# A change to a kernel

A Trainium2 kernel in raw Bass. Each change is traced through the code before it is run; then its result is given, and at the end why.

## The inputs

From the reference program:

~~~python
kernel_name = 'mk_cond_seq_d1_seqx_r4_3995c1'
~~~

The reference program's inputs, by name, type and shape:

~~~text
x: float32 [8, 512, 256]
cond_2048: float32 [8, 512]
mask_BxS_ff1: float32 [8, 512]
L0_cond_norm_w: float32 [256]
L0_cond_norm_b: float32 [256]
L0_cond_q_w: float32 [256, 256]
L0_cond_q_b: float32 [256]
L0_cond_k_w: float32 [256, 256]
L0_cond_k_b: float32 [256]
L0_cond_v_w: float32 [256, 256]
L0_cond_v_b: float32 [256]
L0_cond_emb_w: float32 [512, 512]
L0_cond_emb_b: float32 [512]
L0_cond_sb_norm_w: float32 [256]
L0_cond_sb_norm_b: float32 [256]
L0_cond_out_w: float32 [256, 256]
L0_cond_out_b: float32 [256]
~~~

## The kernel

This version passes the check below. Parts that the changes do not touch are left out, as marked.

~~~python
from contextlib import ExitStack
import concourse.bass as bass
from concourse import mybir
F32 = mybir.dt.float32
BF16 = mybir.dt.bfloat16
ALU = mybir.AluOpType
ACT = mybir.ActivationFunctionType
AXIS_X = mybir.AxisListType.X
P = 128
B, T, D = 8, 512, 256
HEADS = 16
HD = D // HEADS
TE = 512
EPS = 1e-5
MASKED = 1000000.0
CH = T // P
KD = D // P
KE = TE // P
GH = 4
NG = HEADS // GH
GC = GH * HD
STEPS = NG * CH
UNITS = STEPS * GH
# ... lines 24 to 41 stand in the diff
    if kind == "cturn" and i == NG:
        return exists(b + 1)
    return exists(b + db)
def wait(engine, semaphore, count):
    if not isinstance(count, int) or count > 0:
        engine.wait_ge(semaphore, count)
def wait_apart(engine, met, semaphore, count):
    if not isinstance(count, int):
        engine.wait_ge(met, 1)
    wait(engine, semaphore, count)
def attention_layer(nc, x, cond, mask, norm_w, norm_b, q_w, q_b, k_w, k_b, v_w, v_b,
                    emb_w, emb_b, sb_w, sb_b, out_w, out_b, out):
    with ExitStack() as ctx:
        def sb(name, shape, dt=F32):
            return ctx.enter_context(nc.sbuf_tensor(name, shape, dt))
        def psum(name, shape, dt=F32):
            return ctx.enter_context(nc.psum_tensor(name, shape, dt))
        def sem(name):
            return ctx.enter_context(nc.semaphore(name))
        w_qk = sb("w_qk", [P, KD, NG, 2 * GC])
        w_v = sb("w_v", [P, KD, D])
        w_o = sb("w_o", [P, KD, D])
        w_e = sb("w_e", [P, KE, 2 * D])
        nw_col = sb("nw_col", [P, KD])
        nb_col = sb("nb_col", [P, KD])
        nb_wide = sb("nb_wide", [P, KD, P])
        sbw_col = sb("sbw_col", [P, KD])
        sbb_col = sb("sbb_col", [P, KD])
        eb_col = sb("eb_col", [P, 2 * KD])
        qkb_col = sb("qkb_col", [P, NG])
        vb_row = sb("vb_row", [P, D])
        ob_row = sb("ob_row", [P, D])
        ident = sb("ident", [P, P])
        exponent = sb("exponent", [P, CH])
        cond_in = sb("cond_in", [B, TE])
        cond_tanh = sb("cond_tanh", [B, TE])
        cond_silu = sb("cond_silu", [B, TE])
        cond_t = sb("cond_t", [P, KE, B])
        emb_t = sb("emb_t", [P, 2 * KD, B])
        mod_a = sb("mod_a", [P, 2, KD, B])
        mod_b = sb("mod_b", [P, 2, KD, B])
        mod_now = sb("mod_now", [P, 4, KD])
        mask_in = sb("mask_in", [B, T])
        mask_bias = sb("mask_bias", [B, T])
        mask_rest = sb("mask_rest", [B, 2, T])
        mask_parts = sb("mask_parts", [B, PARTS, T], BF16)
        mask_col = sb("mask_col", [P, CH, B])
        mask_now = sb("mask_now", [P, CH])
        x_in = sb("x_in", [P, CH, D])
        spacer = sb("spacer", [P, 1])
        x_stats = sb("x_stats", [P, CH, 6])
        x_mv = sb("x_mv", [P, CH, 2])
        x_negmean = sb("x_negmean", [P, CH])
        x_vareps = sb("x_vareps", [P, CH])
# ... lines 96 to 100 left out
        qk_parts = sb("qk_parts", [P, PARTS, T], BF16)
        q_rows = sb("q_rows", [P, NG, GH, T], BF16)
        k_rows = sb("k_rows", [P, NG, GH, T], BF16)
        negmax = sb("negmax", [P, 2, GH * CH])
# ... lines 105 to 107 left out
        v_rows = sb("v_rows", [P, CH, HEADS, VW])
        probs = sb("probs", [P, P_SLOTS, GH, T])
# ... lines 110 to 112 left out
        y_stats = sb("y_stats", [P, CH, 6])
        y_mv = sb("y_mv", [P, CH, 2])
        y_negmean = sb("y_negmean", [P, CH])
        y_vareps = sb("y_vareps", [P, CH])
        y_rstd = sb("y_rstd", [P, CH])
        y_norm = sb("y_norm", [P, CH, D])
        h_tanh = sb("h_tanh", [P, KD, T])
        h_lin = sb("h_lin", [P, KD, T])
        h_t = sb("h_t", [P, KD, T])
        x_res = sb("x_res", [P, CH, D])
        out_sb = sb("out_sb", [P, CH, D])
# ... lines 124 to 131 stand in the diff
        cond_loaded = sem("cond_loaded")
        mask_loaded = sem("mask_loaded")
        weights_loaded = sem("weights_loaded")
        mask_saved = sem("mask_saved")
        parts_saved = [sem(f"parts_saved{i}") for i in range(PARTS)]
        rows_filled = [sem(f"rows_filled{i}") for i in range(NG)]
# ... lines 138 to 144 stand in the diff
        mask_turned = sem("mask_turned")
        silu_ready = sem("silu_ready")
# ... lines 147 to 153 stand in the diff
        split_chain = sem("split_chain")
        setup_done = sem("setup_done")
# ... lines 156 to 158 left out
        turned = {k: sem(f"{k}_done") for k in ("proj", "yturn", "cturn", "xturn", "hturn", "outp", "vproj")}
        max_done = sem("max_done")
        exp_done = sem("exp_done")
# ... lines 162 to 169 left out
        v_ready = sem("v_ready")
        yt_ready = sem("yt_ready")
        recip_ready = sem("recip_ready")
        y_ready = sem("y_ready")
        bn_ready = sem("bn_ready")
        x_stat_ready = sem("x_stat_ready")
        x_rstd_ready = sem("x_rstd_ready")
        x_norm_ready = sem("x_norm_ready")
        y_stat_ready = sem("y_stat_ready")
        y_rstd_ready = sem("y_rstd_ready")
        y_norm_ready = sem("y_norm_ready")
        now_ready = sem("now_ready")
# ... lines 182 to 184 left out
        res_ready = sem("res_ready")
        out_ready = sem("out_ready")
        x_dram = x.rearrange("b (c p) f -> b p c f", p=P)
        out_dram = out.rearrange("b (c p) f -> b p c f", p=P)
        def batch_of(view, batch):
            return view[bass.ds(batch, 1)].rearrange("a p c f -> (a p) c f")
        def emptied(kind, i, batch):
            if kind == "proj":
                return part0_ready, NG * batch + i + 1
            if kind == "yturn":
                return y_ready, NG * batch + i + 1
            if kind == "cturn":
                return max_split, NG * batch + i + 1
# ... lines 198 to 205 stand in the diff
                if job_exists(kind, i, db, loop_b):
                    return emptied(kind, i, loop_b + db)
# ... lines 208 to 217 left out
        def _(pe):
            pe.wait_ge(weights_loaded, WEIGHT_DMAS * 16)
            pe.wait_ge(wide_ready, 1)
            for g in range(NG):
                for k in range(KD):
                    pe.matmul(st_ps[0][:, g:g + 1], w_qk[:, k, g, :], nb_col[:, k:k + 1],
                              start=(k == 0), stop=(k == KD - 1))
# ... lines 225 to 246 stand in the diff
                if not exists(mb):
                    return
# ... lines 249 to 257 stand in the diff
                    return
                g, c = t // CH, t % CH
# ... lines 260 to 269 stand in the diff
                if not exists(b):
                    return
                g, c = t // CH, t % CH
                if c == 0:
                    pe.wait_ge(v_ready, NG * b + g + 1)
                    wait(pe, yt_ready, NG * b + g)
                pe.wait_ge(exp_done, UNITS * b + GH * (t + 1))
                for h in range(GH):
                    mm = pe.matmul(pv_ps[VW * h:VW * (h + 1), :], v_rows[:, c, g * GH + h, :], probs[:, t % P_SLOTS, h, :],
# ... lines 279 to 288 stand in the diff
                if kind == "proj":
                    pe.wait_ge(xt_ready, KD * (d + 1))
                    for k in range(KD):
                        mm = pe.matmul(ps[:, :], w_qk[:, k, i, :], x_norm_t[:, k, :], start=(k == 0), stop=(k == KD - 1))
                elif kind == "vproj":
                    pe.wait_ge(xt_ready, KD * (d + 1))
                    for c in range(2):
                        tok = (2 * i + c) * P
                        for k in range(KD):
                            mm = pe.matmul(ps[:, c * D:(c + 1) * D], x_norm_t[:, k, tok:tok + P], w_v[:, k, :],
# ... lines 299 to 306 left out
                elif kind == "yturn":
                    pe.wait_ge(yt_ready, NG * d + i + 1)
                    for c in range(CH):
                        mm = pe.transpose(ps[:, c * P:(c + 1) * P], y_t[:, c * P:(c + 1) * P], ident[:, :])
                elif kind == "hturn":
                    pe.wait_ge(y_norm_ready, CH * (d + 1))
                    for c in range(CH):
                        mm = pe.transpose(ps[:, c * P:(c + 1) * P], y_norm[:, c, i * P:(i + 1) * P], ident[:, :])
                else:
                    pe.wait_ge(h_ready, KD * (d + 1))
                    for c in range(2):
                        tok = (2 * i + c) * P
                        for k in range(KD):
                            mm = pe.matmul(ps[:, c * D:(c + 1) * D], h_t[:, k, tok:tok + P], w_o[:, k, :],
                                           start=(k == 0), stop=(k == KD - 1))
# ... lines 322 to 345 stand in the diff
                u = GH * t + h
# ... lines 347 to 363 stand in the diff
                    act.wait_ge(turned["xturn"], KD * d + i + 1)
                    wait(act, turned["proj"], NG * d)
                    act.copy(x_norm_t[:, i, :], ps[:, :]).then_inc(xt_ready, 1)
                elif kind == "vproj":
                    act.wait_ge(turned["vproj"], 2 * d + i + 1)
# ... lines 369 to 387 left out
            def yt_copy(b, t):
                n = t // CH - 1
                b, g = (b, n) if n >= 0 else (b - 1, NG - 1)
                if not exists(b):
                    return
                act.wait_ge(pv_done, STEPS * b + CH * (g + 1))
                wait(act, turned["yturn"], NG * b + g)
                act.copy(y_t[:, :], pv_ps[:, :]).then_inc(yt_ready, 1)
# ... lines 396 to 457 stand in the diff
                if not exists(mb):
                    return
                g, c = step // CH, step % CH
# ... lines 461 to 471 stand in the diff
                    dve.bn_aggr(mv[:, c, :], raw[:, c, :]).then_inc(bn_ready, 1)
                dve.wait_ge(bn_ready, 2 * CH * (nth + 1))
# ... lines 474 to 483 stand in the diff
                    dve.wait_ge(max_filled[slot], 2 * 16 * (lap + 1))
                dve.tensor_copy(max_parts[:, i % 2, 0, :], ps[0:GH * CH, 0:P]).then_inc(split_chain, 1)
                dve.wait_ge(split_chain, n + 1)
# ... lines 487 to 496 stand in the diff
                    wait(dve, y_ready, NG * d + i)
                    dve.reciprocal(y_recip[:, :, :], by_head[:, :, :, HD]).then_inc(recip_ready, 1)
                    dve.wait_ge(recip_ready, NG * d + i + 1)
                    wait(dve, y_norm_ready, CH * d)
                    dve.tensor_tensor(y[:, :, i * GC:(i + 1) * GC].rearrange("p c (h l) -> p c h l", l=HD),
                                      by_head[:, :, :, 0:HD],
                                      y_recip[:, :, :].unsqueeze(3).broadcast_to((P, CH, GH, HD)),
                                      ALU.mult).then_inc(y_ready, 1)
                elif kind == "outp":
                    dve.wait_ge(turned["outp"], 2 * d + i + 1)
                    dve.wait_ge(res_ready, d + 1)
                    wait(dve, out_saved, 2 * 16 * d)
# ... lines 509 to 549 stand in the diff
                return sum(exists(i + 1) + exists(i - 1) for i in range(-1, b)) + (which if exists(b + 1) else 0)
            run(dve, body)
# ... lines 552 to 572 stand in the diff
            def take_rest(b, i, db):
                if not exists(b + db):
                    return
                n = NG * (b + db) + i
                pool.wait_ge(part0_ready, n + 1)
                wait(pool, part1_ready, n)
                wait(pool, part2_ready, n)
                pool.tensor_tensor(qk_rest[:, :], qk_full[:, :], qk_parts[:, 0, :], ALU.subtract).then_inc(rest_ready, 1)
            def take_part2(b, i, db):
                if not exists(b + db):
# ... lines 583 to 589 stand in the diff
                    return
                n = NG * b + g
                pool.wait_ge(v_plain_ready, 2 * (b + 1))
                wait(pool, v_ready, n)
                pool.tensor_tensor(v_biased[:, :, :], v_plain[:, :, g * GC:(g + 1) * GC],
                                   vb_row[:, g * GC:(g + 1) * GC].unsqueeze(1).broadcast_to((P, CH, GC)),
                                   ALU.add).then_inc(v_biased_ready, 1)
                pool.wait_ge(v_biased_ready, n + 1)
                wait(pool, pv_done, STEPS * (b - 1) + CH * (g + 1))
                pool.tensor_tensor(v_rows[:, :, g * GH:(g + 1) * GH, 0:HD],
                                   v_biased[:, :, :].rearrange("p c (h l) -> p c h l", l=HD),
# ... lines 601 to 617 stand in the diff
                    wait(pool, h_lin_ready, KD * (b - 1))
                    for n, src in enumerate((mod_a, mod_b)):
# ... lines 620 to 663 stand in the diff
                    return
# ... lines 665 to 679 stand in the diff
                for first, count in ((0, 3), (3, 2), (5, 1)):
                    sp.dma_start(q_rows[first * HD:(first + count) * HD, i, :, :].rearrange("p h t -> p (h t)"),
                                 q_src[0:count]).then_inc(rows_filled[i], 16)
            def body(b):
# ... lines 684 to 704 stand in the diff
        "L0_cond_sb_norm_w", "L0_cond_sb_norm_b", "L0_cond_out_w", "L0_cond_out_b"]
def kernel(**inputs):
# ... lines 707 to 712 left out
    for name in _INS:
        a = _np.ascontiguousarray(inputs[name])
        arrays[f"in_{name}"] = a
        args.append(nc.dram_tensor(f"in_{name}", a.shape, _mybir.dt.from_np(a.dtype), kind="ExternalInput").ap())
    args.append(nc.dram_tensor("out_0", (B, T, D), F32, kind="ExternalOutput").ap())
# ... lines 718 to 720 left out
~~~

## The check

Each version is built for the chip and then run in the instruction-level simulator with its race detector on. The run must end, and the outputs must be finite and agree with the reference within bounds. A version can fail by a data race, a semaphore race, a deadlock, NaN or inf, wrong values, a read of memory that it has not written, or a refusal by the build. The simulator fills memory that was never written with NaN and refuses most reads of bytes that still belong to an earlier tile.

## Change 1, to the kernel above

~~~diff
--- before.py
+++ after.py
@@ -24,18 +24,27 @@
 MAX_LEAD = 7
 P_SLOTS = 4
 ST_BANKS = 3
-MX_BANKS = 2
+MX_BANKS = 3
 PARTS = 3
 ROWS_PROD = 6 * HD
 ROWS_MASK = ROWS_PROD + PARTS
 ROWS_ALL = ROWS_MASK + 2
 VW = 32
+TWO_ONES = 1.0 + 0x3F80 / 2 ** 23
+MID, END = range(2)
 JOBS = [
-    (0, "proj", 3, 0), (1, "cturn", 1, 0), (1, "yturn", 3, -1), (3, "xturn", 0, 1), (3, "xturn", 1, 1),
-    (4, "proj", 0, 1), (5, "cturn", 2, 0), (5, "yturn", 0, 0), (6, "hturn", 0, -1), (7, "hturn", 1, -1),
-    (8, "proj", 1, 1), (9, "cturn", 3, 0), (9, "yturn", 1, 0), (10, "outp", 0, -1), (11, "outp", 1, -1),
-    (12, "proj", 2, 1), (13, "cturn", 4, 0), (13, "yturn", 2, 0), (14, "vproj", 0, 1), (15, "vproj", 1, 1),
+    (0, END, "proj", 3, 0), (1, MID, "cturn", 1, 0), (2, MID, "yturn", 3, -1), (3, MID, "xturn", 0, 1),
+    (3, END, "xturn", 1, 1), (4, END, "proj", 0, 1), (5, MID, "cturn", 2, 0), (5, END, "vproj", 0, 1),
+    (6, MID, "yturn", 0, 0), (6, END, "vproj", 1, 1), (7, MID, "hturn", 0, -1), (7, END, "hturn", 1, -1),
+    (8, END, "proj", 1, 1), (9, MID, "cturn", 3, 0), (10, MID, "yturn", 1, 0), (10, END, "outp", 0, -1),
+    (12, END, "proj", 2, 1), (13, MID, "cturn", 4, 0), (14, MID, "yturn", 2, 0), (14, END, "outp", 1, -1),
 ]
+def jobs_at(step, place):
+    return [n for n, j in enumerate(JOBS) if j[:2] == (step, place)]
+def bank_of(unit, banks):
+    return unit % banks if unit < UNITS - 1 else 1
+def bank_before(unit, banks):
+    return next(v for v in range(unit - 1, unit - UNITS, -1) if bank_of(v % UNITS, banks) == bank_of(unit, banks))
 def exists(batch):
     return not isinstance(batch, int) or 0 <= batch < B
 def job_exists(kind, i, db, b):
@@ -124,8 +133,8 @@
         st_ps = [psum(f"st_ps{i}", [P, T]) for i in range(ST_BANKS)]
         mx_ps = [psum(f"mx_ps{i}", [P, T]) for i in range(MX_BANKS)]
         pv_ps = psum("pv_ps", [P, T])
-        job_ps = [psum(f"job_ps{i}", [P, T]) for i in range(2)]
-        qk_dram = nc.dram_tensor("qk_dram", (NG, 2, PARTS, HD, GH, T), BF16, kind="Internal").ap()
+        job_ps = psum("job_ps", [P, T])
+        qk_dram = nc.dram_tensor("qk_dram", (NG, PARTS, HD, 2 * GH, T), BF16, kind="Internal").ap()
         mask_dram = nc.dram_tensor("mask_dram", (B, PARTS, T), BF16, kind="Internal").ap()
         x_loaded = sem("x_loaded")
         res_loaded = sem("res_loaded")
@@ -138,7 +147,8 @@
         max_filled = [sem(f"max_filled{i}") for i in range(NG)]
         out_saved = sem("out_saved")
         consts_ready = sem("consts_ready")
-        rows_preset = sem("rows_preset")
+        q_preset = sem("q_preset")
+        k_preset = sem("k_preset")
         wide_ready = sem("wide_ready")
         tanh_ready = sem("tanh_ready")
         bias_summed = sem("bias_summed")
@@ -147,7 +157,8 @@
         cond_turned = sem("cond_turned")
         cond_ready = sem("cond_ready")
         emb_ready = sem("emb_ready")
-        weights_ready = sem("weights_ready")
+        emb_loaded = sem("emb_loaded")
+        scaled = sem("scaled")
         maskp_ready = sem("maskp_ready")
         setup_chain = sem("setup_chain")
         pool_chain = sem("pool_chain")
@@ -198,8 +209,8 @@
             of = {"xturn": xt_ready, "vproj": v_plain_ready, "hturn": h_lin_ready, "outp": out_ready}[kind]
             return of, 2 * batch + i + 1
         def bank_freed(at, b):
-            for back in range(at - 2, at - 2 * len(JOBS), -2):
-                _, kind, i, db = JOBS[back % len(JOBS)]
+            for back in range(at - 1, at - 2 * len(JOBS), -1):
+                _, _, kind, i, db = JOBS[back % len(JOBS)]
                 loop_b = b + back // len(JOBS)
                 if isinstance(loop_b, int) and loop_b < -1:
                     return None
@@ -225,22 +236,25 @@
             for k in range(KD):
                 mm = pe.matmul(st_ps[1][:, 0:D], nb_wide[:, k, :], w_v[:, k, :], start=(k == 0), stop=(k == KD - 1))
             mm.then_inc(bias_summed, 1)
-            pe.wait_ge(consts_ready, 1)
-            pe.wait_ge(mask_loaded, 16)
-            for c in range(CH):
-                mm = pe.transpose(mx_ps[1][:, c * B:(c + 1) * B], mask_in[:, c * P:(c + 1) * P], ident[0:B, 0:B])
-            mm.then_inc(mask_turned, 1)
-            pe.wait_ge(silu_ready, 1)
-            for k in range(KE):
-                mm = pe.transpose(st_ps[2][:, k * B:(k + 1) * B], cond_silu[:, k * P:(k + 1) * P], ident[0:B, 0:B])
-            mm.then_inc(cond_turned, 1)
-            pe.wait_ge(cond_ready, 1)
-            for m in range(2 * KD):
+            pe.wait_ge(scaled, 1)
+            def embedding():
+                pe.wait_ge(mask_loaded, 16)
+                for c in range(CH):
+                    mm = pe.transpose(mx_ps[1][:, c * B:(c + 1) * B], mask_in[:, c * P:(c + 1) * P], ident[0:B, 0:B])
+                mm.then_inc(mask_turned, 1)
+                pe.wait_ge(silu_ready, 1)
                 for k in range(KE):
-                    mm = pe.matmul(mx_ps[0][:, m * B:(m + 1) * B], w_e[:, k, m * P:(m + 1) * P], cond_t[:, k, :],
-                                   start=(k == 0), stop=(k == KE - 1))
-            mm.then_inc(emb_ready, 1)
-            pe.wait_ge(setup_done, 1)
+                    mm = pe.transpose(st_ps[2][:, k * B:(k + 1) * B], cond_silu[:, k * P:(k + 1) * P],
+                                      ident[0:B, 0:B])
+                mm.then_inc(cond_turned, 1)
+                pe.wait_ge(cond_ready, 1)
+                pe.wait_ge(emb_loaded, EMB_DMAS * 16)
+                for m in range(2 * KD):
+                    for k in range(KE):
+                        mm = pe.matmul(mx_ps[0][:, m * B:(m + 1) * B], w_e[:, k, m * P:(m + 1) * P], cond_t[:, k, :],
+                                       start=(k == 0), stop=(k == KE - 1))
+                mm.then_inc(emb_ready, 1)
+                pe.wait_ge(setup_done, 1)
             def max_unit(b, t, h):
                 ahead = t + MAX_LEAD
                 mb, step = (b, ahead) if ahead < STEPS else (b + 1, ahead - STEPS)
@@ -249,9 +263,9 @@
                 g, c = step // CH, step % CH
                 if c == 0 and h == 0:
                     pe.wait_ge(rows_filled[g], ROW_DMAS * 16 * (mb + 1))
-                unit = UNITS * mb + GH * step + h
-                wait(pe, max_done, unit - MX_BANKS + 1)
-                pe.matmul(mx_ps[h % MX_BANKS][:, :], q_rows[0:ROWS_MASK, g, h, c * P:(c + 1) * P],
+                u = GH * step + h
+                wait(pe, max_done, UNITS * mb + bank_before(u, MX_BANKS) + 1)
+                pe.matmul(mx_ps[bank_of(u, MX_BANKS)][:, :], q_rows[0:ROWS_MASK, g, h, c * P:(c + 1) * P],
                           k_rows[0:ROWS_MASK, g, h, :], start=True, stop=True).then_inc(max_ready, 1)
             def st_unit(b, t, h):
                 if not exists(b):
@@ -260,10 +274,8 @@
                 if c == 0 and h == 0:
                     pe.wait_ge(max_filled[g], 2 * 16 * (b + 1))
                 u = GH * t + h
-                before = u - ST_BANKS if u >= ST_BANKS else max(
-                    v for v in range(UNITS) if v % ST_BANKS == u % ST_BANKS) - UNITS
-                wait(pe, exp_done, UNITS * b + before + 1)
-                pe.matmul(st_ps[u % ST_BANKS][:, :], k_rows[0:ROWS_ALL, g, h, c * P:(c + 1) * P],
+                wait(pe, exp_done, UNITS * b + bank_before(u, ST_BANKS) + 1)
+                pe.matmul(st_ps[bank_of(u, ST_BANKS)][:, :], k_rows[0:ROWS_ALL, g, h, c * P:(c + 1) * P],
                           q_rows[0:ROWS_ALL, g, h, :], start=True, stop=True).then_inc(st_ready, 1)
             def pv_step(b, t):
                 b, t = (b, t - 1) if t else (b - 1, STEPS - 1)
@@ -279,10 +291,10 @@
                                    start=(c == 0), stop=(c == CH - 1), tile_position=(0, VW * h), skip_group_check=True)
                 mm.then_inc(pv_done, 1)
             def job(at, b):
-                _, kind, i, db = JOBS[at]
+                _, _, kind, i, db = JOBS[at]
                 if not job_exists(kind, i, db, b):
                     return
-                ps, d = job_ps[at % 2], b + db
+                ps, d = job_ps, b + db
                 freed = bank_freed(at, b)
                 if freed:
                     wait(pe, *freed)
@@ -322,24 +334,23 @@
                 mm.then_inc(turned[kind], 1)
             def body(b):
                 for t in range(STEPS):
-                    jobs = [n for n in range(len(JOBS)) if JOBS[n][0] == t]
                     for h in range(GH):
                         if h == GH // 2:
                             pv_step(b, t)
-                            for n in jobs:
-                                if JOBS[n][1] == "cturn":
-                                    job(n, b)
+                            for n in jobs_at(t, MID):
+                                job(n, b)
                         max_unit(b, t, h)
                         st_unit(b, t, h)
-                    for n in jobs:
-                        if JOBS[n][1] != "cturn":
-                            job(n, b)
+                    for n in jobs_at(t, END):
+                        job(n, b)
+                    if t == 6 and isinstance(b, int) and b == -1:
+                        embedding()
             run(pe, body)
         @block.scalar
         def _(act):
             act.wait_ge(cond_loaded, 16)
             act.activation(cond_tanh[:, :], cond_in[:, :], ACT.Tanh, scale=0.5).then_inc(tanh_ready, 1)
-            act.wait_ge(setup_done, 1)
+            act.wait_ge(scaled, 1)
             def exp_unit(b, t, h):
                 if not exists(b):
                     return
@@ -347,17 +358,17 @@
                 if h == 0:
                     wait(act, pv_done, STEPS * b + t - P_SLOTS + 1)
                 act.wait_ge(st_ready, UNITS * b + u + 1)
-                act.activation(probs[:, t % P_SLOTS, h, :], st_ps[u % ST_BANKS][:, :], ACT.Exp).then_inc(exp_done, 1)
+                act.activation(probs[:, t % P_SLOTS, h, :], st_ps[bank_of(u, ST_BANKS)][:, :], ACT.Exp).then_inc(exp_done, 1)
             def read_job(at, b):
-                _, kind, i, db = JOBS[at]
+                _, _, kind, i, db = JOBS[at]
                 if not job_exists(kind, i, db, b):
                     return
-                ps, d = job_ps[at % 2], b + db
+                ps, d = job_ps, b + db
                 if kind == "proj":
                     act.wait_ge(turned["proj"], NG * d + i + 1)
                     wait(act, rest_ready, NG * d + i)
                     act.activation(qk_full[:, :], ps[:, :], ACT.Identity, bias=qkb_col[:, i:i + 1])
-                    wait(act, parts_saved[0], 2 * 16 * (NG * d + i))
+                    wait(act, parts_saved[0], 16 * (NG * d + i))
                     act.activation(qk_parts[:, 0, :], ps[:, :], ACT.Identity,
                                    bias=qkb_col[:, i:i + 1]).then_inc(part0_ready, 1)
                 elif kind == "xturn":
@@ -396,62 +407,67 @@
             def body(b):
                 for t in range(STEPS):
                     exp_unit(b, t, 0)
-                    for n, j in enumerate(JOBS):
-                        if j[0] == t - 1:
+                    for n in jobs_at(t - 1, END):
+                        read_job(n, b)
+                    exp_unit(b, t, 1)
+                    exp_unit(b, t, 2)
+                    if t % CH == 0:
+                        yt_copy(b, t)
+                    for n in jobs_at(t, MID):
+                        if JOBS[n][2] != "cturn":
                             read_job(n, b)
-                        elif t == 0 and j[0] == STEPS - 1:
-                            if not isinstance(b, int) or b > -1:
-                                read_job(n, b - 1)
-                    for h in range(1, GH):
-                        if t % CH == 0 and h == GH - 1:
-                            yt_copy(b, t)
-                        exp_unit(b, t, h)
+                    exp_unit(b, t, 3)
+                    for n in jobs_at(t, MID):
+                        if JOBS[n][2] == "cturn":
+                            read_job(n, b)
             run(act, body)
         @block.vector
         def _(dve):
-            dve.memset(q_rows[ROWS_PROD:P, :, :, :], 1.0).then_inc(rows_preset, 1)
-            dve.memset(k_rows[ROWS_PROD:P, :, :, :], 1.0).then_inc(rows_preset, 1)
-            dve.wait_ge(mask_loaded, 16)
-            dve.tensor_scalar(mask_bias[:, :], mask_in[:, :], -1.0, MASKED, ALU.add, ALU.mult).then_inc(setup_chain, 1)
-            dve.wait_ge(setup_chain, 1)
-            dve.tensor_copy(mask_parts[:, 0, :], mask_bias[:, :]).then_inc(setup_chain, 1)
-            dve.wait_ge(setup_chain, 2)
-            dve.tensor_tensor(mask_rest[:, 0, :], mask_bias[:, :], mask_parts[:, 0, :], ALU.subtract).then_inc(setup_chain, 1)
-            dve.wait_ge(setup_chain, 3)
-            dve.tensor_copy(mask_parts[:, 1, :], mask_rest[:, 0, :]).then_inc(setup_chain, 1)
-            dve.wait_ge(setup_chain, 4)
-            dve.tensor_tensor(mask_rest[:, 1, :], mask_rest[:, 0, :], mask_parts[:, 1, :], ALU.subtract).then_inc(setup_chain, 1)
-            dve.wait_ge(setup_chain, 5)
-            dve.tensor_copy(mask_parts[:, 2, :], mask_rest[:, 1, :]).then_inc(maskp_ready, 1)
-            dve.wait_ge(tanh_ready, 1)
-            dve.scalar_tensor_tensor(cond_tanh[:, :], cond_tanh[:, :], 1.0, cond_in[:, :], ALU.add, ALU.mult
-                                     ).then_inc(setup_chain, 1)
-            dve.wait_ge(setup_chain, 6)
-            dve.tensor_scalar(cond_silu[:, :], cond_tanh[:, :], 0.5, None, ALU.mult).then_inc(silu_ready, 1)
-            dve.wait_ge(weights_loaded, WEIGHT_DMAS * 16)
-            dve.wait_ge(bias_summed, 1)
-            dve.tensor_tensor(qkb_col[:, :], qkb_col[:, :], st_ps[0][:, 0:NG], ALU.add)
-            dve.tensor_tensor(vb_row[:, :], vb_row[:, :], st_ps[1][:, 0:D], ALU.add)
-            for k in range(KD):
-                dve.tensor_scalar(w_qk[:, k, :, :], w_qk[:, k, :, :], nw_col[:, k:k + 1], None, ALU.mult)
-                dve.tensor_scalar(w_v[:, k, :], w_v[:, k, :], nw_col[:, k:k + 1], None, ALU.mult)
-            dve.tensor_scalar(w_o[:, :, :], w_o[:, :, :], 0.5, None, ALU.mult)
-            dve.wait_ge(mask_turned, 1)
-            dve.tensor_copy(mask_col[:, :, :], mx_ps[1][:, 0:CH * B].rearrange("p (c b) -> p c b", b=B))
-            dve.wait_ge(cond_turned, 1)
-            dve.tensor_copy(cond_t[:, :, :], st_ps[2][:, 0:KE * B].rearrange("p (k b) -> p k b", b=B)).then_inc(cond_ready, 1)
-            dve.wait_ge(emb_ready, 1)
-            for m in range(2 * KD):
-                dve.tensor_scalar(emb_t[:, m, :], mx_ps[0][:, m * B:(m + 1) * B], eb_col[:, m:m + 1],
-                                  1.0 if m < KD else 0.0, ALU.add, ALU.add).then_inc(setup_chain, 1)
-            dve.wait_ge(setup_chain, 6 + 2 * KD)
-            for k in range(KD):
-                dve.tensor_scalar(mod_a[:, 0, k, :], emb_t[:, k, :], sbw_col[:, k:k + 1], None, ALU.mult)
-                dve.scalar_tensor_tensor(mod_b[:, 0, k, :], emb_t[:, k, :], sbb_col[:, k:k + 1], emb_t[:, KD + k, :],
-                                         ALU.mult, ALU.add).then_inc(setup_chain, 1)
-            dve.wait_ge(setup_chain, 6 + 3 * KD)
-            dve.tensor_scalar(mod_a[:, 1, :, :], mod_a[:, 0, :, :], 0.5, None, ALU.mult)
-            dve.tensor_scalar(mod_b[:, 1, :, :], mod_b[:, 0, :, :], 0.5, None, ALU.mult).then_inc(setup_done, 1)
+            dve.memset(k_rows[ROWS_PROD:P, :, :, :].bitcast(F32), TWO_ONES).then_inc(k_preset, 1)
+            def scale_weights():
+                dve.wait_ge(weights_loaded, WEIGHT_DMAS * 16)
+                dve.wait_ge(bias_summed, 1)
+                dve.tensor_tensor(qkb_col[:, :], qkb_col[:, :], st_ps[0][:, 0:NG], ALU.add)
+                dve.tensor_tensor(vb_row[:, :], vb_row[:, :], st_ps[1][:, 0:D], ALU.add)
+                for k in range(KD):
+                    dve.tensor_scalar(w_qk[:, k, :, :], w_qk[:, k, :, :], nw_col[:, k:k + 1], None, ALU.mult)
+                    dve.tensor_scalar(w_v[:, k, :], w_v[:, k, :], nw_col[:, k:k + 1], None, ALU.mult)
+                dve.tensor_scalar(w_o[:, :, :], w_o[:, :, :], 0.5, None, ALU.mult).then_inc(scaled, 1)
+            def mask_rows():
+                dve.wait_ge(mask_loaded, 16)
+                dve.tensor_scalar(mask_bias[:, :], mask_in[:, :], -1.0, MASKED, ALU.add, ALU.mult).then_inc(setup_chain, 1)
+                dve.wait_ge(setup_chain, 1)
+                dve.tensor_copy(mask_parts[:, 0, :], mask_bias[:, :]).then_inc(setup_chain, 1)
+                dve.wait_ge(setup_chain, 2)
+                dve.tensor_tensor(mask_rest[:, 0, :], mask_bias[:, :], mask_parts[:, 0, :], ALU.subtract).then_inc(setup_chain, 1)
+                dve.wait_ge(setup_chain, 3)
+                dve.tensor_copy(mask_parts[:, 1, :], mask_rest[:, 0, :]).then_inc(setup_chain, 1)
+                dve.wait_ge(setup_chain, 4)
+                dve.tensor_tensor(mask_rest[:, 1, :], mask_rest[:, 0, :], mask_parts[:, 1, :], ALU.subtract).then_inc(setup_chain, 1)
+                dve.wait_ge(setup_chain, 5)
+                dve.tensor_copy(mask_parts[:, 2, :], mask_rest[:, 1, :]).then_inc(maskp_ready, 1)
+                dve.wait_ge(tanh_ready, 1)
+                dve.scalar_tensor_tensor(cond_tanh[:, :], cond_tanh[:, :], 1.0, cond_in[:, :], ALU.add, ALU.mult
+                                         ).then_inc(setup_chain, 1)
+                dve.wait_ge(setup_chain, 6)
+                dve.tensor_scalar(cond_silu[:, :], cond_tanh[:, :], 0.5, None, ALU.mult).then_inc(silu_ready, 1)
+            def embedding():
+                dve.wait_ge(mask_turned, 1)
+                dve.tensor_copy(mask_col[:, :, :], mx_ps[1][:, 0:CH * B].rearrange("p (c b) -> p c b", b=B))
+                dve.wait_ge(cond_turned, 1)
+                dve.tensor_copy(cond_t[:, :, :], st_ps[2][:, 0:KE * B].rearrange("p (k b) -> p k b", b=B)).then_inc(cond_ready, 1)
+                dve.wait_ge(emb_ready, 1)
+                for m in range(2 * KD):
+                    dve.tensor_scalar(emb_t[:, m, :], mx_ps[0][:, m * B:(m + 1) * B], eb_col[:, m:m + 1],
+                                      1.0 if m < KD else 0.0, ALU.add, ALU.add).then_inc(setup_chain, 1)
+                dve.wait_ge(setup_chain, 6 + 2 * KD)
+                for k in range(KD):
+                    dve.tensor_scalar(mod_a[:, 0, k, :], emb_t[:, k, :], sbw_col[:, k:k + 1], None, ALU.mult)
+                    dve.scalar_tensor_tensor(mod_b[:, 0, k, :], emb_t[:, k, :], sbb_col[:, k:k + 1], emb_t[:, KD + k, :],
+                                             ALU.mult, ALU.add).then_inc(setup_chain, 1)
+                dve.wait_ge(setup_chain, 6 + 3 * KD)
+                dve.tensor_scalar(mod_a[:, 1, :, :], mod_a[:, 0, :, :], 0.5, None, ALU.mult)
+                dve.tensor_scalar(mod_b[:, 1, :, :], mod_b[:, 0, :, :], 0.5, None, ALU.mult).then_inc(setup_done, 1)
             def max_unit(b, t, h):
                 ahead = t + MAX_LEAD
                 mb, step = (b, ahead) if ahead < STEPS else (b + 1, ahead - STEPS)
@@ -461,11 +477,11 @@
                 if c == 0 and h == 0:
                     wait(dve, turned["cturn"], NG * mb + g - 1)
                 dve.wait_ge(max_ready, UNITS * mb + GH * step + h + 1)
-                dve.tensor_reduce(negmax[:, g % 2, h * CH + c:h * CH + c + 1], mx_ps[h % MX_BANKS][:, :],
+                dve.tensor_reduce(negmax[:, g % 2, h * CH + c:h * CH + c + 1], mx_ps[bank_of(GH * step + h, MX_BANKS)][:, :],
                                   AXIS_X, ALU.max, negate=True).then_inc(max_done, 1)
-            def stats(src, raw, mv, negmean, vareps, ready, nth):
-                for c in range(CH):
-                    dve.bn_stats(raw[:, c, :], src[:, c, :]).then_inc(bn_ready, 1)
+            def stats(src, raw, c):
+                dve.bn_stats(raw[:, c, :], src[:, c, :]).then_inc(bn_ready, 1)
+            def moments(raw, mv, negmean, vareps, ready, nth):
                 dve.wait_ge(bn_ready, 2 * CH * nth + CH)
                 dve.memset(spacer[:, :], 0.0)
                 for c in range(CH):
@@ -474,10 +490,10 @@
                 dve.tensor_scalar(negmean[:, :], mv[:, :, 0], -1.0, None, ALU.mult)
                 dve.tensor_scalar(vareps[:, :], mv[:, :, 1], EPS, None, ALU.add).then_inc(ready, 1)
             def split_max(at, b):
-                _, kind, i, db = JOBS[at]
+                _, _, kind, i, db = JOBS[at]
                 if not job_exists(kind, i, db, b):
                     return
-                ps, n = job_ps[at % 2], NG * b + i
+                ps, n = job_ps, NG * b + i
                 dve.wait_ge(turned["cturn"], n + 1)
                 if not isinstance(b, int) or n >= 2:
                     lap, slot = (b, i - 2) if i >= 2 else (b - 1, i - 2 + NG)
@@ -487,10 +503,10 @@
                 dve.tensor_tensor(max_parts[:, i % 2, 1, :], ps[0:GH * CH, 0:P], max_parts[:, i % 2, 0, :],
                                   ALU.subtract).then_inc(max_split, 1)
             def read_job(at, b):
-                _, kind, i, db = JOBS[at]
+                _, _, kind, i, db = JOBS[at]
                 if not job_exists(kind, i, db, b):
                     return
-                ps, d = job_ps[at % 2], b + db
+                ps, d = job_ps, b + db
                 if kind == "yturn":
                     by_head = ps[:, :].rearrange("p (c h w) -> p c h w", h=GH, w=VW)
                     dve.wait_ge(turned["yturn"], NG * d + i + 1)
@@ -509,41 +525,67 @@
                     dve.tensor_tensor(out_sb[:, 2 * i:2 * i + 2, :], ps[:, :].rearrange("p (c f) -> p c f", f=D),
                                       x_res[:, 2 * i:2 * i + 2, :], ALU.add).then_inc(out_ready, 1)
             def late_job(at, b):
-                _, kind, i, db = JOBS[at]
+                _, _, kind, i, db = JOBS[at]
                 if not job_exists(kind, i, db, b):
                     return
                 d = b + db
                 if kind == "proj":
                     n = NG * d + i
                     dve.wait_ge(rest_ready, n + 1)
-                    wait(dve, parts_saved[1], 2 * 16 * n)
+                    wait(dve, parts_saved[1], 16 * n)
                     dve.tensor_copy(qk_parts[:, 1, :], qk_rest[:, :]).then_inc(part1_ready, 1)
                 elif kind == "hturn":
                     dve.wait_ge(h_lin_ready, KD * d + i + 1)
                     wait(dve, turned["outp"], 2 * d)
                     dve.scalar_tensor_tensor(h_t[:, i, :], h_tanh[:, i, :], 1.0, h_lin[:, i, :], ALU.add, ALU.mult
                                              ).then_inc(h_ready, 1)
+            def x_stat(b, t, h):
+                if not exists(b + 1):
+                    return
+                if t == 0:
+                    if h == 0:
+                        dve.wait_ge(x_loaded, X_DMAS * 16 * (b + 2))
+                        wait(dve, x_norm_ready, CH * (b + 1))
+                    stats(x_in, x_stats, h)
+                elif h == 0:
+                    moments(x_stats, x_mv, x_negmean, x_vareps, x_stat_ready, nth_stats(b, 0))
+            def y_stat(b, t, h):
+                if not exists(b - 1):
+                    return
+                if t == 3:
+                    if h == 0:
+                        dve.wait_ge(y_ready, NG * b)
+                        wait(dve, y_norm_ready, CH * (b - 1))
+                    stats(y, y_stats, h)
+                elif h == 0:
+                    moments(y_stats, y_mv, y_negmean, y_vareps, y_stat_ready, nth_stats(b, 1))
             def body(b):
                 for t in range(STEPS):
-                    max_unit(b, t, 0)
-                    for n, j in enumerate(JOBS):
-                        if j[0] == t - 1:
-                            read_job(n, b)
-                    for h in range(1, GH):
+                    for h in range(GH):
                         max_unit(b, t, h)
-                    for n, j in enumerate(JOBS):
-                        if j[0] == t and j[1] == "cturn":
-                            split_max(n, b)
-                        elif j[0] == t - 1:
-                            late_job(n, b)
-                    if t == 0 and exists(b + 1):
-                        dve.wait_ge(x_loaded, 16 * (b + 2))
-                        wait(dve, x_norm_ready, CH * (b + 1))
-                        stats(x_in, x_stats, x_mv, x_negmean, x_vareps, x_stat_ready, nth_stats(b, 0))
-                    if t == 2 and exists(b - 1):
-                        dve.wait_ge(y_ready, NG * b)
-                        wait(dve, y_norm_ready, CH * (b - 1))
-                        stats(y, y_stats, y_mv, y_negmean, y_vareps, y_stat_ready, nth_stats(b, 1))
+                        if h == 0:
+                            for n in jobs_at(t - 1, END):
+                                read_job(n, b)
+                            for n in jobs_at(t - 2, END):
+                                late_job(n, b)
+                        if h == 1:
+                            for n in jobs_at(t, MID):
+                                if JOBS[n][2] == "cturn":
+                                    split_max(n, b)
+                            for n in jobs_at(t - 1, MID):
+                                late_job(n, b)
+                        if h == 2:
+                            for n in jobs_at(t, MID):
+                                read_job(n, b)
+                        if t in (0, 1):
+                            x_stat(b, t, h)
+                        if t in (3, 4):
+                            y_stat(b, t, h)
+                    if t == 1 and isinstance(b, int) and b == -1:
+                        scale_weights()
+                        mask_rows()
+                    if t == 6 and isinstance(b, int) and b == -1:
+                        embedding()
             def nth_stats(b, which):
                 if not isinstance(b, int):
                     return 2 * b + which
@@ -552,21 +594,24 @@
         @block.gpsimd
         def _(pool):
             pool.memset(ident[:, :], 1.0).then_inc(pool_chain, 1)
+            pool.memset(exponent[:, :], -0.5)
             pool.wait_ge(pool_chain, 1)
             pool.affine_select(ident[:, :], ident[:, :], pattern=[[-1, P]], compare_op=ALU.is_equal, fill=0.0,
                                base=0, channel_multiplier=1).then_inc(consts_ready, 1)
-            pool.memset(exponent[:, :], -0.5)
-            pool.memset(v_rows[:, :, :, :], 0.0).then_inc(pool_chain, 1)
-            pool.wait_ge(pool_chain, 2)
-            pool.memset(v_rows[:, :, :, HD:HD + 1], 1.0).then_inc(pool_chain, 1)
+            pool.wait_ge(consts_ready, 1)
+            pool.memset(q_rows[ROWS_PROD:P, :, :, :].bitcast(F32), TWO_ONES).then_inc(q_preset, 1)
+            pool.wait_ge(q_preset, 1)
             pool.wait_ge(weights_loaded, WEIGHT_DMAS * 16)
             pool.tensor_copy(nb_wide[:, :, :], nb_col[:, :].unsqueeze(2).broadcast_to((P, KD, P))).then_inc(wide_ready, 1)
-            pool.wait_ge(setup_done, 1)
-            pool.wait_ge(pool_chain, 3)
+            def preset_values():
+                pool.memset(v_rows[:, :, :, :], 0.0).then_inc(pool_chain, 1)
+                pool.wait_ge(pool_chain, 2)
+                pool.memset(v_rows[:, :, :, HD:HD + 1], 1.0).then_inc(pool_chain, 1)
+                pool.wait_ge(pool_chain, 3)
             def norm(src, dst, negmean, vareps, rstd, stat_ready, rstd_ready, norm_ready, d):
                 pool.wait_ge(stat_ready, d + 1)
                 pool.tensor_tensor(rstd[:, :], vareps[:, :], exponent[:, :], ALU.pow).then_inc(rstd_ready, 1)
-                wait_apart(pool, setup_done, rstd_ready, d + 1)
+                wait_apart(pool, wide_ready, rstd_ready, d + 1)
                 for c in range(CH):
                     pool.tensor_scalar(dst[:, c, :], src[:, c, :], negmean[:, c:c + 1], rstd[:, c:c + 1],
                                        ALU.add, ALU.mult).then_inc(norm_ready, 1)
@@ -583,7 +628,7 @@
                     return
                 n = NG * (b + db) + i
                 pool.wait_ge(part1_ready, n + 1)
-                wait(pool, parts_saved[2], 2 * 16 * n)
+                wait(pool, parts_saved[2], 16 * n)
                 pool.tensor_tensor(qk_parts[:, 2, :], qk_rest[:, :], qk_parts[:, 1, :], ALU.subtract).then_inc(part2_ready, 1)
             def values(b, g):
                 if not exists(b):
@@ -601,17 +646,14 @@
                                    mask_now[:, :].unsqueeze(2).unsqueeze(3).broadcast_to((P, CH, GH, HD)),
                                    ALU.mult).then_inc(v_ready, 1)
             def body(b):
-                if exists(b):
-                    wait(pool, v_ready, NG * b)
-                    pool.tensor_copy(mask_now[:, :], mask_col[:, :, bass.ds(b, 1)].rearrange("p c b -> p (c b)")
-                                     ).then_inc(now_ready, 1)
-                    pool.wait_ge(now_ready, b + 1)
-                values(b, 0)
                 take_rest(b, 3, 0)
                 if exists(b + 1):
                     wait(pool, turned["xturn"], KD * (b + 1))
                     norm(x_in, x_norm, x_negmean, x_vareps, x_rstd, x_stat_ready, x_rstd_ready, x_norm_ready, b + 1)
                 take_part2(b, 3, 0)
+                if isinstance(b, int) and b == -1:
+                    preset_values()
+                values(b, 3)
                 if exists(b - 1):
                     wait(pool, turned["hturn"], KD * (b - 1))
                     norm(y, y_norm, y_negmean, y_vareps, y_rstd, y_stat_ready, y_rstd_ready, y_norm_ready, b - 1)
@@ -620,44 +662,56 @@
                         mm = pool.tensor_copy(mod_now[:, 2 * n:2 * n + 2, :],
                                               src[:, :, :, bass.ds(b - 1, 1)].rearrange("p a k b -> p a (k b)"))
                     mm.then_inc(mod_ready, 1)
-                values(b, 1)
-                take_rest(b, 0, 1)
-                take_part2(b, 0, 1)
-                if exists(b - 1):
-                    pool.wait_ge(res_loaded, 16 * b)
-                    pool.tensor_tensor(x_res[:, :, :], x_res[:, :, :],
-                                       ob_row[:, :].unsqueeze(1).broadcast_to((P, CH, D)), ALU.add).then_inc(res_ready, 1)
-                for g in (1, 2):
-                    values(b, g + 1)
+                for g in range(NG - 1):
                     take_rest(b, g, 1)
                     take_part2(b, g, 1)
+                    if g == 0 and exists(b + 1):
+                        wait(pool, v_ready, NG * (b + 1))
+                        if isinstance(b, int) and b == -1:
+                            pool.wait_ge(setup_done, 1)
+                        pool.tensor_copy(mask_now[:, :], mask_col[:, :, bass.ds(b + 1, 1)].rearrange("p c b -> p (c b)")
+                                         ).then_inc(now_ready, 1)
+                        pool.wait_ge(now_ready, b + 2)
+                    values(b + 1, g)
+                    if g == 0 and exists(b - 1):
+                        pool.wait_ge(res_loaded, 16 * b)
+                        pool.tensor_tensor(x_res[:, :, :], x_res[:, :, :],
+                                           ob_row[:, :].unsqueeze(1).broadcast_to((P, CH, D)), ALU.add).then_inc(res_ready, 1)
             run(pool, body)
         @block.sync
         def _(sp):
-            sp.dma_start(x_in[:, :, :], batch_of(x_dram, 0)).then_inc(x_loaded, 16)
-            sp.dma_start(mask_in[:, :], mask[:, :]).then_inc(mask_loaded, 16)
-            sp.dma_start(cond_in[:, :], cond[:, :]).then_inc(cond_loaded, 16)
+            for c in range(X_DMAS):
+                sp.dma_start(x_in[:, 2 * c:2 * c + 2, :], batch_of(x_dram, 0)[:, 2 * c:2 * c + 2, :]).then_inc(x_loaded, 16)
             with nc.allow_non_contiguous_dma(reason="small vectors, once"):
-                loads = []
+                loads = [(nb_col[:, :], norm_b.rearrange("(k p) -> p k", p=P)),
+                         (nw_col[:, :], norm_w.rearrange("(k p) -> p k", p=P))]
                 for k in range(KD):
                     for n, w in enumerate((q_w, k_w)):
                         loads.append((w_qk[:, k, :, n * GC:(n + 1) * GC],
                                       w[k * P:(k + 1) * P, :].rearrange("p (g c) -> p g c", c=GC)))
-                for dst, src in ((w_v, v_w), (w_o, out_w), (w_e, emb_w)):
-                    loads.append((dst[:, :, :], src.rearrange("(k p) n -> p k n", p=P)))
-                for dst, src in ((nw_col, norm_w), (nb_col, norm_b), (sbw_col, sb_w), (sbb_col, sb_b), (eb_col, emb_b)):
-                    loads.append((dst[:, :], src.rearrange("(k p) -> p k", p=P)))
                 for n, src in enumerate((q_b, k_b)):
                     loads.append((qkb_col[n * GC:(n + 1) * GC, :], src.rearrange("(g c) -> c g", c=GC)))
-                for dst, src in ((vb_row, v_b), (ob_row, out_b)):
-                    loads.append((dst[:, :], src.rearrange("(a n) -> a n", a=1).broadcast_to((P, D))))
+                loads.append((w_v[:, :, :], v_w.rearrange("(k p) n -> p k n", p=P)))
+                loads.append((vb_row[:, :], v_b.rearrange("(a n) -> a n", a=1).broadcast_to((P, D))))
+                loads.append((w_o[:, :, :], out_w.rearrange("(k p) n -> p k n", p=P)))
                 assert len(loads) == WEIGHT_DMAS
                 for dst, src in loads:
                     sp.dma_start(dst, src).then_inc(weights_loaded, 16)
+                sp.dma_start(mask_in[:, :], mask[:, :]).then_inc(mask_loaded, 16)
+                sp.dma_start(cond_in[:, :], cond[:, :]).then_inc(cond_loaded, 16)
+                loads = [(sbw_col[:, :], sb_w.rearrange("(k p) -> p k", p=P)),
+                         (sbb_col[:, :], sb_b.rearrange("(k p) -> p k", p=P)),
+                         (eb_col[:, :], emb_b.rearrange("(k p) -> p k", p=P)),
+                         (ob_row[:, :], out_b.rearrange("(a n) -> a n", a=1).broadcast_to((P, D))),
+                         (w_e[:, :, :], emb_w.rearrange("(k p) n -> p k n", p=P))]
+                assert len(loads) == EMB_DMAS
+                for dst, src in loads:
+                    sp.dma_start(dst, src).then_inc(emb_loaded, 16)
             sp.wait_ge(maskp_ready, 1)
             sp.dma_start(mask_dram[:, :, :], mask_parts[:, :, :]).then_inc(mask_saved, 16)
             sp.wait_ge(mask_saved, 16)
-            sp.wait_ge(rows_preset, 2)
+            sp.wait_ge(q_preset, 1)
+            sp.wait_ge(k_preset, 1)
             def spread(b, i, db):
                 d = b + db
                 if not exists(d):
@@ -665,15 +719,14 @@
                 n = NG * d + i
                 for part, ready in enumerate((part0_ready, part1_ready, part2_ready)):
                     sp.wait_ge(ready, n + 1)
-                    for m in range(2):
-                        sp.dma_start(qk_dram[i, m, part].rearrange("l h t -> h l t"),
-                                     qk_parts[m * GC:(m + 1) * GC, part, :]).then_inc(parts_saved[part], 16)
+                    sp.dma_start(qk_dram[i, part].rearrange("l h t -> h l t"), qk_parts[:, part, :]
+                                 ).then_inc(parts_saved[part], 16)
                 sp.dma_start(k_rows[ROWS_PROD:ROWS_MASK, i, :, :],
                              mask_dram[bass.ds(d, 1)].rearrange("a s t -> (a s) t").unsqueeze(1).broadcast_to(
                                  (PARTS, GH, T))).then_inc(rows_filled[i], 16)
-                q_src, k_src = (qk_dram[i, m].rearrange("s l h t -> s l (h t)") for m in range(2))
+                q_src, k_src = (qk_dram[i, :, :, m * GH:(m + 1) * GH, :].rearrange("s l h t -> s l (h t)") for m in range(2))
                 for part in range(PARTS):
-                    sp.wait_ge(parts_saved[part], 2 * 16 * (n + 1))
+                    sp.wait_ge(parts_saved[part], 16 * (n + 1))
                     first, count = (0, 3, 5)[part], PARTS - part
                     sp.dma_start(k_rows[first * HD:(first + count) * HD, i, :, :].rearrange("p h t -> p (h t)"),
                                  k_src[part:part + 1].broadcast_to((count, HD, GH * T))).then_inc(rows_filled[i], 16)
@@ -684,21 +737,26 @@
                 if exists(b + 1):
                     wait_apart(sp, maskp_ready, x_norm_ready, CH * (b + 1))
                     if not isinstance(b, int) or b >= 0:
-                        sp.dma_start(x_in[:, :, :], batch_of(x_dram, b + 1)).then_inc(x_loaded, 16)
+                        for c in range(X_DMAS):
+                            sp.dma_start(x_in[:, 2 * c:2 * c + 2, :], batch_of(x_dram, b + 1)[:, 2 * c:2 * c + 2, :]
+                                         ).then_inc(x_loaded, 16)
                 spread(b, 3, 0)
                 spread(b, 0, 1)
                 spread(b, 1, 1)
-                if exists(b - 1):
-                    for i in range(2):
+                for i in range(2):
+                    if exists(b - 1):
                         wait_apart(sp, maskp_ready, out_ready, 2 * (b - 1) + i + 1)
                         sp.dma_start(batch_of(out_dram, b - 1)[:, 2 * i:2 * i + 2, :], out_sb[:, 2 * i:2 * i + 2, :]
                                      ).then_inc(out_saved, 16)
+                    if i == 0:
+                        spread(b, 2, 1)
                 if exists(b):
                     sp.dma_start(x_res[:, :, :], batch_of(x_dram, b)).then_inc(res_loaded, 16)
-                spread(b, 2, 1)
             run(sp, body)
             sp.wait_ge(out_saved, 2 * 16 * B)
-WEIGHT_DMAS = 2 * KD + 3 + 5 + 2 + 2
+X_DMAS = 2
+WEIGHT_DMAS = 2 + 2 * KD + 2 + 3
+EMB_DMAS = 5
 ROW_DMAS = 7
 _INS = ["x", "cond_2048", "mask_BxS_ff1", "L0_cond_norm_w", "L0_cond_norm_b", "L0_cond_q_w", "L0_cond_q_b",
         "L0_cond_k_w", "L0_cond_k_b", "L0_cond_v_w", "L0_cond_v_b", "L0_cond_emb_w", "L0_cond_emb_b",
~~~

### Trace

1. The diff, hunk by hunk.
- Constants: `MX_BANKS` 2 to 3, `TWO_ONES`, a new `JOBS` table with MID/END, `bank_of`, `bank_before`.
- PSUM and DRAM: `job_ps` becomes one bank; `qk_dram` gets layout (NG, PARTS, HD, 2*GH, T).
- Semaphores: `q_preset`, `k_preset`, `emb_loaded`, `scaled` are new; `rows_preset` and `weights_ready` go.
- `bank_freed` walks back one job at a time.
- PE: the `consts_ready` wait goes, `scaled` is awaited, embedding moves to t=6 of b=-1, banks come from `bank_of`, jobs split by place.
- ACT: starts after `scaled`; job reads move.
- DVE: setup is split over t=1 and t=6 of b=-1; stats are spread; late jobs move.
- Pool: memsets move, values are computed up to one batch ahead, `setup_done` is awaited before `mask_now`.
- SP: loads are reordered, x comes in two DMAs, one save per part, `spread(b, 2, 1)` moves forward.

2. PSUM size: 3 `st_ps` + 3 `mx_ps` + 1 `pv_ps` + 1 `job_ps` = 8 banks of 2 KiB, exactly the 16 KiB per partition. SBUF does not grow.

3. Do the bank rotations protect each reuse? Units 60..63 take banks 0, 1, 2, 1; the next batch's 0, 1, 2 take 0, 1, 2. `bank_before(0,3)` tries -1 (bank 1), -2 (2), -3 (1), -4 (0), so -4, and the wait is `UNITS*b - 3`. `bank_before(1,3)` gives -1, and `bank_before(63,3)` gives 61. Unit 30 gives 27. PE, ACT and DVE all index with `bank_of`, so writer and reader agree.

4. `TWO_ONES` has fp32 bits 0x3F800000 + 0x3F80 = 0x3F803F80, two bf16 ones. The view covers 512 bf16 = 256 fp32 per group and head in each partition, starting at partition 96. SP waits for both presets before any row DMA, and PE reads rows after `rows_filled`.

5. Is `ident` ready with PE's `consts_ready` wait gone? PE waits `wide_ready`; Pool increments it after `pool.wait_ge(consts_ready, 1)`. Closed. `exponent` is set before `affine_select` on the same queue, and `consts_ready` is awaited before the first pow.

6. Load counts: 2 + 4 + 2 + 3 = 11, and `WEIGHT_DMAS` = 2+4+2+3 = 11. The embedding list has 5. `eb_col`, `sbw_col`, `sbb_col` are read by DVE after `emb_ready`, which PE raises after `emb_loaded` 80. `ob_row` is read by Pool after `setup_done`. `x_loaded` is awaited at 32*(b+2), the full count of both DMAs, and the next pair is issued only after `x_norm_ready`.

7. Setup at b=-1. DVE: t=0 bn_stats, t=1 moments, then `scale_weights` needs `bias_summed`, which PE raises before waiting `scaled`. ACT raises `tanh_ready` before waiting `scaled`. `qkb_col`, `w_qk`, `w_v`, `w_o` are changed before `scaled`. PE then runs xturn (t=3), proj 0 (4), vproj 0 (5), vproj 1 (6), and embedding.
DVE at t=6, h=0 runs `late_job` of proj 0, needing `rest_ready` 1. Pool reaches `take_rest(-1,0,1)` after norm and `preset_values` without `setup_done`. DVE then enters embedding. Pool's `setup_done` wait comes after `take_part2`. No cycle. First `max_unit` for batch 0 is t=9, after `setup_done`, so the mx and st banks are free of setup data.

8. One job bank: does PE block its own reader? At t=3 xturn 1 (END) needs ACT's read of xturn 0, which sits between exp 2 and exp 3; PE has already issued st 2. At t=5 vproj 0 needs `max_split`, done by DVE after max h=1. At t=7 hturn 1 needs ACT's read of hturn 0, likewise before exp 3. MID jobs behind an END job of step t-1 need its read, which follows exp 0 or max 0; those behind a MID job of step t-1 need a read that DVE makes in that step. All can proceed.

9. Does the backward walk skip a real predecessor in a register-indexed loop? For at=0 it names outp 1 of loop b-1, batch b-2, count `2*(b-2)+2`. Should the register loop begin at b=1, that is 0, while the true last job of loop 0 is yturn 2 (14, MID), read by DVE at t=14, h=2. How `run` peels is left out. Yet PE, before proj 3 at the end of t=0, has passed `max_unit` h=3, which waits for the reduce three units earlier, t=0 h=0 of DVE. VectorE is strict FIFO, and that reduce stands behind the t=14 read and the waits among it. The bank is empty by then. For other jobs with db=-1 the predecessor exists from b=1.

10. `qk_dram`: partition p = h*16 + l, h 0..3 for q and 4..7 for k; the write is `"l h t -> h l t"` over 8 heads and the reads slice `m*GH:(m+1)*GH`, where (h t) is contiguous. One DMA per part gives 16 each, and the waits are 16*n, 16*(n+1). Rows of group 0 are rewritten after proj 0 (t=4 END), behind all max and st units of that group; groups 1, 2, 3 follow at 8, 12 and the next 0.

11. Row deadlines: group 0 of the next batch at t=9 (proj at 4, part 1 at 6), group 1 at 13 (proj 8, part 1 at 10), group 2 at the next t=1 (proj 12, part 1 at 14), group 3 at t=5 (proj 0, part 1 at 2). SP reaches `spread(b,2,1)` after outp 0, read at t=11. Each comes earlier in program order.

12. Pool values: `values(b+1, g)` waits `pv_done` STEPS*b + CH*(g+1), met at t=4, 8, 12. `values(b,3)` waits the last pv of b-1, issued at t=0. `mask_now` is rewritten after `v_ready` NG*(b+1), so after `values(b,3)`. ACT's rewrite of `v_plain` at t=6 has its guard in left-out lines; whatever v count it asks up to NG*(b+1) is reachable, as `values(b,3)` precedes `take_rest(b,0,1)`.

13. y path: pv of group 3 ends at t=0, yt_copy t=0, yturn 3 at t=2, DVE reads at h=2, y stats at t=3 and 4, Pool norm, hturn at 7, late jobs at t=8 and 9, outp 0 at 10. DVE's yturn 0 at t=6 waits `y_norm_ready` CH*b, which Pool gives after t=4. `bn_ready` counts stay in order x then y: stats add 4, the aggregates 4. `yt_copy` at t=8 needs yturn 0 (t=6); at t=12 yturn 1 (10); at the next t=0 yturn 2 (14).

14. x_norm_t: the xturn copy waits `turned["proj"]` NG*d, whose last proj 3 follows both vproj on PE, where matmuls complete in program order. x load for b+1 needs SP past outp 1, read by DVE at t=15, before the wait at the next t=0. `x_res` is added once per batch, after `res_loaded` 16*b.

15. Weighing: no step found a fault. The riskiest access is proj 3's write into the single `job_ps` after loop 0, where the named wait may be empty; `wait(pe, max_done, UNITS * mb + bank_before(u, MX_BANKS) + 1)` with DVE's in-order queue closes it. What remains is the left-out `run` and the ACT guard on `v_plain`. The forecast is that the version passes.

Verdict before the run: it passes the check (chance of passing: 80 in 100).

### Result

The version passed the check.

## Why change 1 passed

A near version failed with a data race:

~~~text
RaceCondition: Serialization hazard (Pool instruction with Q7 core 6 writing SBUF partitions 96-111 then Pool instruction with Q7 core 0 writing SBUF partitions 96-111): the earlier instruction is Pool instruction #8 and engine Pool is only synchronized with Pool instructions through #5 when the current instruction issues; two Q7 cores both reading, or both writing, the same 16 SBUF partitions at the same time can corrupt data and hang the Pool engine (seen on trn2 hardware). Make the Pool engine wait for the earlier instruction's completion before it issues the current one.
Earlier instruction:
[cut]
~~~

From that version to this one (the hunks that bear on the fault; 2 others are left out):

~~~diff
--- before.py
+++ after.py
@@ -423,5 +424,5 @@
         @block.vector
         def _(dve):
-            dve.memset(k_rows[ROWS_PROD:P, :, :, :].bitcast(F32), TWO_ONES).then_inc(rows_preset, 1)
+            dve.memset(k_rows[ROWS_PROD:P, :, :, :].bitcast(F32), TWO_ONES).then_inc(k_preset, 1)
             def scale_weights():
                 dve.wait_ge(weights_loaded, WEIGHT_DMAS * 16)
@@ -598,8 +599,9 @@
             pool.affine_select(ident[:, :], ident[:, :], pattern=[[-1, P]], compare_op=ALU.is_equal, fill=0.0,
                                base=0, channel_multiplier=1).then_inc(consts_ready, 1)
-            pool.memset(q_rows[ROWS_PROD:P, :, :, :].bitcast(F32), TWO_ONES).then_inc(rows_preset, 1)
+            pool.wait_ge(consts_ready, 1)
+            pool.memset(q_rows[ROWS_PROD:P, :, :, :].bitcast(F32), TWO_ONES).then_inc(q_preset, 1)
+            pool.wait_ge(q_preset, 1)
             pool.wait_ge(weights_loaded, WEIGHT_DMAS * 16)
             pool.tensor_copy(nb_wide[:, :, :], nb_col[:, :].unsqueeze(2).broadcast_to((P, KD, P))).then_inc(wide_ready, 1)
-            pool.wait_ge(consts_ready, 1)
             def preset_values():
                 pool.memset(v_rows[:, :, :, :], 0.0).then_inc(pool_chain, 1)
@@ -653,11 +655,4 @@
                     preset_values()
                 values(b, 3)
-                if exists(b + 1):
-                    wait(pool, v_ready, NG * (b + 1))
-                    if isinstance(b, int) and b == -1:
-                        pool.wait_ge(setup_done, 1)
-                    pool.tensor_copy(mask_now[:, :], mask_col[:, :, bass.ds(b + 1, 1)].rearrange("p c b -> p (c b)")
-                                     ).then_inc(now_ready, 1)
-                    pool.wait_ge(now_ready, b + 2)
                 if exists(b - 1):
                     wait(pool, turned["hturn"], KD * (b - 1))
@@ -671,4 +666,11 @@
                     take_rest(b, g, 1)
                     take_part2(b, g, 1)
+                    if g == 0 and exists(b + 1):
+                        wait(pool, v_ready, NG * (b + 1))
+                        if isinstance(b, int) and b == -1:
+                            pool.wait_ge(setup_done, 1)
+                        pool.tensor_copy(mask_now[:, :], mask_col[:, :, bass.ds(b + 1, 1)].rearrange("p c b -> p (c b)")
+                                         ).then_inc(now_ready, 1)
+                        pool.wait_ge(now_ready, b + 2)
                     values(b + 1, g)
                     if g == 0 and exists(b - 1):
~~~

The version holds, and the easiest break was the new Pool memset of `q_rows[ROWS_PROD:P, ...]`. `ROWS_PROD` is 96, and a Pool instruction's cores are counted from its start partition, so core 0 writes 96-111. The `ident` and `exponent` instructions start at 0, so there core 6 writes 96-111. Different tensors do not help: the message's rule concerns two cores writing the same 16 partitions.

In the near version the memset followed `affine_select` with no wait, and `pool.wait_ge(consts_ready, 1)` came only later. The message's core 6 then core 0 order fits that pair; the part printed names no tensors, so `affine_select` as the earlier instruction is likely. Here that wait stands before the memset. `pool.wait_ge(q_preset, 1)` guards the opposite order, core 0 then core 6 of the `nb_wide` copy. Only Pool raises `q_preset`; the old `rows_preset` was also raised by DVE's memset. Before this change both row memsets ran on DVE.

The near version also held a likely deadlock, not run. Pool waited `setup_done` before `take_rest(-1, 0, 1)`, while DVE's `late_job` at t=6 waits `rest_ready` 1 ahead of `embedding()`, which raises `setup_done`. Here that wait follows `take_part2`.

On a chip. No chip run of this version is shown, and a pass in the simulator leaves that open.

The trace in hindsight. The forecast was right. Step 7 closed one real risk: the `setup_done` wait now follows `take_part2`, so `rest_ready` 1 can arrive before DVE's embedding. The trace missed the other: steps 4 and 5 checked the bits, the presets and `ident`, but not which Q7 core writes partitions 96-111 in neighbouring Pool instructions. The waits on `consts_ready` and `q_preset` close that. Step 9 rested partly on the left-out `run`, and step 12 on the unseen ACT guard of `v_plain`. The pass settles both in the simulator, including reuse of the single `job_ps`. Step 3's counts -4, -1 and 61 recount correctly.

To carry over. When a Pool instruction with a nonzero start partition is added, list the cores that its neighbours use on the same 16 partitions, and require a completion wait or an explicit drain on each side where the cores differ and both read, or both write, those partitions, even if the tensors differ. When setup moves into the main loop, follow each setup wait through the job semaphores that its producer needs first.
